# A change to a kernel

A Trainium2 kernel in raw Bass for eight cores. Each change is traced through the code before it is run; then its result is given, and at the end why.

## The inputs

From the reference program:

~~~python
kernel_name = 'mk_decoder_postln_d2_seqx_r8_bf7d46'
~~~

The reference program's inputs, by name, type and shape, before any split over the cores:

~~~text
x: float32 [32, 128, 128]
ctx_1024: float32 [32, 128, 128]
fside_BxSx4_0: float32 [32, 128, 4]
L0_attn_Wq: float32 [128, 128]
L0_attn_bq: float32 [128]
L0_attn_Wk: float32 [32, 128]
L0_attn_bk: float32 [32]
L0_attn_Wv: float32 [32, 128]
L0_attn_bv: float32 [32]
L0_attn_Wo: float32 [128, 128]
L0_attn_bo: float32 [128]
L0_xattn_Wq: float32 [128, 1024]
L0_xattn_Wk: float32 [128, 1024]
L0_xattn_Wv: float32 [128, 1024]
L0_xattn_Wo: float32 [1024, 128]
L0_ffn_switch_w: float32 [128, 8]
L0_ffn_switch_b: float32 [8]
L0_ffn_w1: float32 [8, 128, 512]
L0_ffn_b1: float32 [8, 512]
L0_ffn_w2: float32 [8, 512, 128]
L0_ffn_b2: float32 [8, 128]
L1_attn_w_qkv: float32 [3072, 128]
L1_attn_w_out: float32 [128, 1024]
L1_attn_b_out: float32 [128]
L1_xattn_Wq: float32 [1024, 128]
L1_xattn_bq: float32 [1024]
L1_xattn_Wk: float32 [1024, 128]
L1_xattn_bk: float32 [1024]
L1_xattn_Wv: float32 [1024, 128]
L1_xattn_bv: float32 [1024]
L1_xattn_Wo: float32 [128, 1024]
L1_xattn_bo: float32 [128]
L1_xattn_Wg: float32 [16, 8]
L1_xattn_bg: float32 [16]
L1_ffn_router_w: float32 [128, 8]
L1_ffn_router_b: float32 [8]
L1_ffn_w1: float32 [8, 128, 512]
L1_ffn_b1: float32 [8, 512]
L1_ffn_w2: float32 [8, 512, 128]
L1_ffn_b2: float32 [8, 128]
~~~

## The kernel

This version passes the check below. Parts that the changes do not touch are left out, as marked.

~~~python
from contextlib import ExitStack
import numpy as np
import concourse.bass as bass
from concourse import mybir
F32 = mybir.dt.float32
BF16 = mybir.dt.bfloat16
F32R = mybir.dt.float32r
I32 = mybir.dt.int32
NO_SIGN = 0x7FFFFFFF
ALU = mybir.AluOpType
ACT = mybir.ActivationFunctionType
AX = mybir.AxisListType
NCORES = 8
NB = 32 // NCORES
S = 128
D = 128
# ... lines 17 to 19 left out
E = 8
F = 512
FC = F // 128
HB = 2
HALVES = NB // HB
TB = HB * S
# ... lines 26 to 63 left out
class Core:
    def __init__(self, nc, stack, dram):
        self.nc, self.stack, self.dram = nc, stack, dram
# ... lines 67 to 69 left out
        self.stored = self.sem("outputs_stored")
        self.bank = [stack.enter_context(nc.psum_tensor(f"bank{i}", [128, 512], F32)) for i in range(8)]
        self.x_all = self.sb("x_all", [128, NB * D])
        self.xT_all = self.sb("xT_all", [128, NB * S])
        self.cT_all = self.sb("cT_all", [128, NB * S])
        self.logits_all = self.sb("logits_all", [128, NB * E])
        self.ident = self.sb("ident", [128, 128])
        self.half_power = self.sb("half_power", [128, HB])
        self.eps_tile = self.sb("eps_tile", [128, HB])
# ... lines 79 to 107 left out
    def sem(self, name):
        if name not in self.sems:
            self.sems[name] = self.nc.alloc_semaphore(name)
        return self.sems[name]
    def wait_apart(self, v, sem, value):
        v.wait_ge(sem, value)
        v.tensor_copy(self.dve_mark[:, :], self.eps_tile[:, 0:1])
# ... lines 115 to 123 left out
    for bank in banks:
# ... lines 125 to 129 left out
class Geometry:
# ... lines 131 to 137 left out
        self.core, self.dram, self.emb = core, core.dram, emb
# ... lines 139 to 163 left out
    def load(self, sp):
        sp.dma_start(self.boxes, self.dram["boxes_wide"]).then_inc(self.s_in, 16)
# ... lines 166 to 179 left out
    def gpsimd(self, pool):
        K = self.K
        def prepare():
# ... lines 183 to 185 left out
            pool.tensor_tensor(self.size_j, hi_j, lo_j, ALU.subtract).then_inc(self.s_pre, 1)
            pool.wait_ge(self.s_pre, 1)
            pool.tensor_scalar(self.size, self.size, 1.0, 1.0, ALU.mult, ALU.add)
            pool.tensor_scalar(self.size_j, self.size_j, 1.0, 1.0, ALU.mult, ALU.add).then_inc(self.s_pre, 1)
            pool.tensor_tensor(lo[0:K], lo[0:K], hi[0:K], ALU.add)
            pool.tensor_tensor(lo_j[0:K], lo_j[0:K], hi_j[0:K], ALU.add).then_inc(self.s_pre, 1)
            pool.wait_ge(self.s_pre, 3)
            pool.tensor_scalar(lo[0:K], lo[0:K], 0.5, 0.0, ALU.mult, ALU.add)
            pool.tensor_scalar(lo_j[0:K], lo_j[0:K], 0.5, 0.0, ALU.mult, ALU.add).then_inc(self.s_pre, 1)
# ... lines 195 to 198 left out
    def vector(self, v):
        K, pos = self.K, self.pos
        def distance(q):
# ... lines 202 to 207 left out
            v.tensor_tensor(t, t, self.grid(self.size, q, 0, K), ALU.mult).then_inc(self.s_dist, 1)
# ... lines 209 to 214 left out
        def difference(q):
            v.wait_ge(self.s_log, 1)
            v.tensor_tensor(self.by_pairs(pos, q, K, 128), self.grid(self.lo, q, K, 128),
                            self.columns(self.lo_j, q, K, 128), ALU.subtract).then_inc(self.s_diff, 1)
        def angle(q, part):
            t, m, n = self.pair(pos, q), self.turns, 5 * q
            if part == 0:
                v.wait_ge(self.s_log, 2)
                v.wait_ge(self.s_diff, q + 1)
                v.tensor_scalar(t, t, 100.0, None, ALU.mult).then_inc(self.s_ang, 1)
                v.wait_ge(self.s_ang, n + 1)
                v.tensor_scalar(m, t, float(1 / (2 * np.pi)), MAGIC, ALU.mult, ALU.add).then_inc(self.s_ang, 1)
            elif part == 1:
                v.wait_ge(self.s_ang, n + 2)
                v.tensor_scalar(m, m, MAGIC, None, ALU.subtract).then_inc(self.s_ang, 1)
# ... lines 230 to 278 left out
class Tail:
    def __init__(self, core, st, name, bank, bias=None, router=None, x_ready=None, b0=0, done=0):
        self.core, self.bank, self.bias, self.router, self.x_ready = core, bank, bias, router, x_ready
# ... lines 282 to 285 left out
        self.stats = sb("stats", [128, 6])
        self.mv = sb("mv", [128, 2])
        self.vpe = sb("vpe", [128, 1])
        self.rstd = sb("rstd", [128, 1])
        sem = lambda n: core.sem(f"{name}_{n}")
# ... lines 291 to 302 left out
    def tokens(self, t, b):
        return t[:, (b % NB) * 128:(b % NB + 1) * 128]
    def residual(self, v, b):
# ... lines 306 to 313 left out
        if self.bias is not None:
            v.tensor_tensor(self.res[:, :], self.res[:, :], self.bias, ALU.add).then_inc(self.res_step, 1)
            v.wait_ge(self.res_step, n + 2)
        v.bn_stats(self.stats[:, :], self.res[:, :]).then_inc(self.res_step, 1)
        self.core.wait_apart(v, self.res_step, n + self.steps - 1)
        v.bn_aggr(self.mv[:, :], self.stats[:, :]).then_inc(self.res_step, 1)
# ... lines 320 to 326 left out
    def normalise(self, v, b):
        v.wait_ge(self.rstd_ready, b + 1)
        v.tensor_scalar(self.tokens(self.core.x_all, b), self.res[:, :], self.mv[:, 0:1], self.rstd[:, 0:1],
                        ALU.subtract, ALU.mult).then_inc(self.xn_ready, 1)
    def turn_x(self, pe, b, bank):
        pe.wait_ge(self.xn_ready, b + 1)
        pe.transpose(bank, self.tokens(self.core.x_all, b), self.core.ident[:, :]).then_inc(self.x_turned, 1)
    def move_xT(self, act, b, bank):
        act.wait_ge(self.x_turned, b + 1)
        act.activation(self.tokens(self.core.xT_all, b), bank, ACT.Copy).then_inc(self.x_moved, 1)
# ... lines 337 to 340 left out
    def move_logits(self, v, b):
        v.wait_ge(self.logits_ready, b + 1)
        lb = b % NB
        v.tensor_tensor(self.core.logits_all[:, lb * E:(lb + 1) * E], self.bank[:, S:S + E], self.router[1],
                        ALU.add).then_inc(self.logits_moved, 1)
# ... lines 346 to 351 left out
def rope_phase(core, st, scratch):
    dram = core.dram
    HD, VW = 8, 32
    sb = lambda n, shape: core.sb(f"rope_{n}", shape, stack=st)
    sem = lambda n: core.sem(f"rope_{n}")
# ... lines 357 to 370 left out
    out_w = sb("out_w", [128, 2 * D])
    wo, bias = out_w[:, 0:D], out_w[:, D:2 * D]
# ... lines 373 to 379 left out
    s_w = sem("weights_loaded")
# ... lines 381 to 391 left out
    s_pT = sem("probsT_ready")
    s_ctx = sem("context_ready")
    s_raw = sem("raw_context_moved")
    s_back = sem("raw_context_turned")
    s_inv = sem("sums_inverted")
    s_norm = sem("context_scaled")
    s_cT = sem("context_turned")
    s_cTm = sem("contextT_ready")
    X_LOADS = 2
# ... lines 401 to 411 stand in the diff
    def tensor(pe):
        def project(b, part):
# ... lines 414 to 423 stand in the diff
                    mm = pe.transpose(bank_j[1][:, r * S:(r + 1) * S],
                                      qpad[:, 4 * r:4 * r + 4, :].rearrange("p h d -> p (h d)"), core.ident[:, :])
                mm.then_inc(s_prj[1], 1)
                pe.wait_ge(s_mov[0], 2 * b + 1)
                pe.transpose(bank_j[0][:, 0:S], kpad[:, :, :].rearrange("p h d -> p (h d)"),
                             core.ident[:, :]).then_inc(s_prj[0], 1)
        def scores(b, i):
            t, par = HG * b + i, b % 2
            pe.wait_ge(s_mov[0], 2 * (b + 1))
# ... lines 433 to 437 left out
        def turn_probs(b, i):
# ... lines 439 to 442 left out
            for g in range(G):
                mm = pe.transpose(bank_p[:, g * S:(g + 1) * S], probs[:, i, g, :], core.ident[:, :])
            mm.then_inc(s_turn, 1)
        def weigh_values(b):
# ... lines 447 to 450 left out
            for g in range(G):
                mm = pe.matmul(bank_o[32 * g:32 * g + 32, :], val[:, b % 2, g, :],
                               probsT[:, g, :, :].rearrange("p i n -> p (i n)"), start=True, stop=True)
            mm.then_inc(s_ctx, 1)
        def turn_back(b):
# ... lines 456 to 458 left out
            for i in range(HG):
                mm = pe.transpose(bank_b[:, i * S:(i + 1) * S], raw[:, i, :], core.ident[:, :])
            mm.then_inc(s_back, 1)
        def turn_context(b):
            pe.wait_ge(s_norm, b + 1)
            pe.transpose(bank_b[:, 0:S], ctx[:, b % 2, :, :].rearrange("p h d -> p (h d)"),
                         core.ident[:, :]).then_inc(s_cT, 1)
        def project_out(b):
# ... lines 467 to 469 left out
            pe.matmul(bank_t[:, 0:D], ctxT[:, :], wo[:, :], start=True, stop=True).then_inc(tail.out_ready, 1)
# ... lines 471 to 477 left out
        def quarter(k, g):
            if k == -1:
                if g == 0:
                    pe.wait_ge(s_ones, 1)
                    warm(5)
                    pe.wait_ge(s_w, 16 * FIRST_LOADS)
# ... lines 484 to 509 left out
    def vector(v):
        def rotate(b):
            v.wait_ge(s_prj[0], 2 * b + 1)
            v.tensor_tensor(z[:, :], bank_j[0][:, 0:192], bqkv[:, :], ALU.add).then_inc(s_mov[0], 1)
# ... lines 514 to 521 left out
            v.tensor_tensor(zs3[:, :, 4:8], z3[:, :, 0:8:2], wide(sin, 4, 8), ALU.mult).then_inc(s_rope, 1)
# ... lines 523 to 527 left out
            v.tensor_tensor(kpad[:, :, 0:8], zc3[:, 16:20, :], zs3[:, 16:20, :], ALU.add).then_inc(s_pad, 1)
# ... lines 529 to 535 left out
        def shift(b, g):
# ... lines 537 to 543 left out
            v.tensor_tensor(shifted[:, g % 2, :, :], sc, top[:, g % 2, :].rearrange("p (h a) -> p h a", a=1)
                            .broadcast_to([128, HG, S]), ALU.subtract).then_inc(s_shift, 1)
        def scale_context(b):
# ... lines 547 to 551 left out
            v.tensor_tensor(ctx[:, b % 2, :, :].rearrange("p (g i) d -> p g i d", g=G),
                            o4[:, :, :, 0:HD], i4.broadcast_to([128, G, HG, HD]), ALU.mult).then_inc(s_norm, 1)
        def quarter(k, g):
            if k == -1:
                if g == 0:
# ... lines 557 to 562 left out
                    v.wait_ge(s_w, 16 * FIRST_LOADS)
# ... lines 564 to 643 left out
def cross_phase(core, st, layer, x_before, xT_before, router, emb=None, scratch=None):
    dram = core.dram
# ... lines 646 to 648 left out
    HD, CH, FILLS = 64, 8, 3
    SCALE = float(HD) ** -0.5
    sb = lambda n, shape, dt=F32: core.sb(f"cross{layer}_{n}", shape, dt, stack=st)
    sem = lambda n: core.sem(f"cross_{n}")
# ... lines 653 to 669 left out
    s_w = core.sem(f"cross{layer}_weights_loaded")
# ... lines 671 to 684 left out
    if boxes:
# ... lines 686 to 702 left out
        s_bias = sem("bias_step")
# ... lines 704 to 709 left out
    before = core.take_banks(
        1 + 3 * layer, bank0=(s_exp, G * BEND), bank1=(s_exp, G * BEND), bank2=(s_pT, G * BEND),
        bank4=(s_mov[1 if boxes else 0], FILLS * BEND), bank6=(tail.logits_moved, BEND),
        **(dict(bank7=(s_cTm, 2 * BEND), bank5=(s_gated, G * NB), bank3=(s_gated, G * NB)) if boxes
           else dict(bank3=(s_cTm, 2 * BEND), bank5=(s_mov[1], FILLS * BEND))))
# ... lines 715 to 718 left out
    def load(sp):
        for t, source in wl:
            sp.dma_start(t, source).then_inc(s_w, 16)
    def load_weights(sp):
        for t, n in zip((wq, wk, wv), "qkv"):
            sp.dma_start(t, dram[f"{w}_w{n}"]).then_inc(w_loaded[0], 16)
        sp.dma_start(wo, dram[w + "_wo"].rearrange("(c p) n -> p c n", p=128)).then_inc(w_loaded[0], 16)
# ... lines 726 to 734 left out
    def tensor(pe):
# ... lines 736 to 742 left out
        def project(b, part, banks):
# ... lines 744 to 748 left out
            for k in banks:
                fill(k, b, part)
                if part < 2:
                    wt = (wq, wk)[part]
                    source = (core.xT_all, core.cT_all)[part][:, c0:c0 + S]
                    for cc in range(4):
                        c = 4 * k + cc
                        mm = pe.matmul(bank_j(b, k)[:, cc * S:(cc + 1) * S], wt[:, c * 128:(c + 1) * 128], source,
                                       start=True, stop=True)
                else:
                    mm = pe.matmul(bank_j(b, k)[:, :], core.cT_all[:, c0:c0 + S], wv[:, k * 512:(k + 1) * 512],
                                   start=True, stop=True)
                mm.then_inc(s_prj[k], 1)
        def scores(b, g):
# ... lines 763 to 767 left out
            for i in range(HG):
                for odd in range(2):
                    h = head(g + odd, i)
                    c, r = h // 2, HD * (h % 2)
                    mm = pe.matmul(bank_s[odd][:, i * S:(i + 1) * S], qT[r:r + HD, par, c, :],
                                   kT[r:r + HD, par, c, :], start=True, stop=True)
                    if i == HG - 1:
                        mm.then_inc(s_scores, 1)
        def box_weights(b, g):
# ... lines 777 to 784 left out
            for X in range(2):
                pe.matmul(bank_g[X][:, :], ones[:, :], bg_wide[:, h0:h0 + 8, :].rearrange("p h n -> p (h n)"),
                          start=True, stop=False, skip_group_check=True)
                for j in range(4):
                    out = bank_g[X][:, :].rearrange("p (h n) -> p h n", h=8)
                    mm = pe.matmul(out[:, :, 16 * j:16 * j + 16], feats[:, par, 4 * X + j, :],
                                   wbox[:, h0:h0 + 8, :], start=False, stop=(j == 3), skip_group_check=True)
            mm.then_inc(s_box, 1)
        def turn_probs(b, g):
# ... lines 794 to 797 left out
            for i in range(HG):
                mm = pe.transpose(bank_p[:, i * S:(i + 1) * S], probs[:, g, i, :], core.ident[:, :])
            mm.then_inc(s_turn, 1)
        def weigh_values(b, half):
# ... lines 802 to 807 left out
            for cc in range(4):
                for odd in range(2):
                    h = 8 * half + 2 * cc + odd
                    mm = pe.matmul(bank_o[HD * odd:HD * odd + HD, cc * S:(cc + 1) * S], val[:, b % 2, h, :],
                                   probsT[:, h, :], start=True, stop=True)
            mm.then_inc(s_ctx, 1)
        def project_out(b):
# ... lines 815 to 817 left out
            elif boxes:
                pe.wait_ge(s_bias, 3)
            for c in range(CH):
                mm = pe.matmul(bank_t[:, 0:D], ctxT[:, c, :], wo[:, c, :], start=(c == 0), stop=(c == CH - 1))
            mm.then_inc(tail.out_ready, 1)
# ... lines 823 to 825 left out
        def fold_value_bias():
            pe.wait_ge(s_bias, 1)
            for c in range(CH):
                mm = pe.matmul(bank_t[:, 3 * D:4 * D], bv_wide[:, c, :], wo[:, c, :], start=(c == 0),
                               stop=(c == CH - 1))
            mm.then_inc(s_bias, 1)
        def quarter(k, g):
            b = B0 + k
            now, last, older = 0 <= k < NB, 0 <= k - 1 < NB, k >= 2
            if k <= -2:
                return
            if k == -1:
                if g == 0:
                    pe.wait_ge(s_w, 16 * len(wl))
# ... lines 840 to 880 left out
    def vector(v):
        def empty(b, part):
# ... lines 883 to 896 left out
            else:
                v.tensor_scalar(dst.rearrange("p c n -> p (c n)"), bank_j(b, 1)[:, :], (SCALE, 1.0)[part], None,
                                ALU.mult).then_inc(s_mov[1], 1)
        def gate(b, g):
# ... lines 901 to 910 left out
            v.tensor_reduce(sums[:, g, :], probs[:, g, :, :], AX.X, ALU.add).then_inc(s_sum, 1)
# ... lines 912 to 918 left out
        def normalise_probs(b, g):
# ... lines 920 to 927 left out
            v.tensor_tensor(probs[:, g, :, :], probs[:, g, :, :], inv[:, g, :].rearrange("p (h a) -> p h a", a=1)
                            .broadcast_to([128, HG, S]), ALU.mult).then_inc(s_norm, 1)
# ... lines 930 to 935 left out
        def split_box_bias():
            v.wait_ge(s_w, 16 * len(wl))
            v.tensor_scalar(bq[:, :], bq[:, :], SCALE, None, ALU.mult).then_inc(s_bq, 1)
# ... lines 939 to 954 left out
        def quarter(k, g):
            b = B0 + k
            now, last, older = 0 <= k < NB, 0 <= k - 1 < NB, k >= 2
# ... lines 958 to 961 left out
            if k == -2:
                if g == 1:
                    v.tensor_copy(bv_wide[:, :, :], bv[:, :].rearrange("p (c a) -> p c a", a=1)
                                  .broadcast_to([128, CH, 128])).then_inc(s_bias, 1)
                return
            if k == -1:
                if g == 0:
                    v.wait_ge(s_w, 16 * len(wl))
# ... lines 970 to 994 left out
            if boxes and (k, g) == (1, 2):
                v.wait_ge(s_bias, 2)
                v.tensor_tensor(bias[:, :], bias[:, :], bank_t[:, 3 * D:4 * D], ALU.add).then_inc(s_bias, 1)
# ... lines 998 to 1002 left out
    def scalar(act):
# ... lines 1004 to 1029 left out
        def exponentials(b, g):
# ... lines 1031 to 1034 left out
            for i in range(HG):
                at, minus_top = bank_s[g % 2][:, i * S:(i + 1) * S], top[:, g % 2, i:i + 1]
# ... lines 1037 to 1048 left out
        def quarter(k, g):
            b = B0 + k
            now, last, older = 0 <= k < NB, 0 <= k - 1 < NB, k >= 2
            if k <= -2:
                return
            if k == -1:
                if g == 0:
                    act.wait_ge(s_w, 16 * len(wl))
# ... lines 1057 to 1086 left out
class Experts:
    GATE_STEPS, GATE_EXP = (9, 18), (2, 8)
    def __init__(self, core):
        self.core = core
        sb, sem = core.sb, lambda n: core.sem("experts_" + n)
# ... lines 1092 to 1094 left out
        self.b1 = sb("experts_b1", [128, 2, E, FC])
        self.b2 = sb("experts_b2", [128, E * D])
        self.order = sb("experts_order", [128, E])
        self.hid = sb("experts_hidden", [128, 2, FC, TB])
        self.acc = sb("experts_acc", [128, 2, HB, D])
        self.gates = sb("experts_gates", [128, 2, HB, E])
        self.t_a = sb("experts_t_a", [128, HB, E])
        self.t_b = sb("experts_t_b", [128, HB, E])
        self.t_c = sb("experts_t_c", [128, HB, E])
        self.m_a = sb("experts_m_a", [128, HB])
        self.m_b = sb("experts_m_b", [128, HB])
        self.m_c = sb("experts_m_c", [128, HB])
        self.m_d = sb("experts_m_d", [128, HB])
        self.m_e = sb("experts_m_e", [128, HB])
        self.stats = sb("experts_stats", [128, HB, 6])
        self.mv = sb("experts_mv", [128, HB, 2])
        self.vpe = sb("experts_vpe", [128, HB])
        self.rstd = sb("experts_rstd", [128, HB])
# ... lines 1113 to 1119 left out
        self.s_gate = sem("gate_step")
        self.s_gexp = sem("gate_exp")
        self.s_b2 = sem("second_biases_loaded")
        self.s_h = sem("hidden_ready")
        self.s_a = sem("activated")
        self.s_y = sem("y_ready")
        self.s_bias = sem("bias_added")
        self.s_acc = sem("accumulated")
        self.s_norm = sem("norm_step")
# ... lines 1129 to 1134 stand in the diff
                .then_inc(self.s_small, 16)
        sp.dma_start(self.order[:, :], broadcast_rows(self.core.dram["order"], 128)).then_inc(self.s_small, 16)
    def load_b2(self, sp, layer):
        if layer > 0:
            sp.wait_ge(self.s_xn, HALVES * layer)
        sp.dma_start(self.b2[:, :], broadcast_rows(self.core.dram[f"f{layer}_b2"].rearrange("e d -> (e d)"), 128))\
            .then_inc(self.s_b2, 16)
    def load_w1(self, sp, layer, pair):
        sp.dma_start(self.w1[layer][:, 2 * pair:2 * pair + 2, :],
                     self.core.dram[f"f{layer}_w1"][2 * pair:2 * pair + 2].rearrange("e p f -> p e f"))\
            .then_inc(self.s_w1[layer], 16)
    def load_w2(self, sp, layer):
        if layer > 0:
            sp.wait_ge(self.s_y, E * HALVES * layer)
        for e in range(E):
            sp.dma_start(self.w2[:, e, :, :],
                         self.core.dram[f"f{layer}_w2"][e].rearrange("(c p) n -> p c n", p=128))\
                .then_inc(self.s_w2, 16)
    def split(self):
        def scalar(act):
            def quarter(k, g):
                if g == 1:
                    if k == 0:
                        act.wait_ge(self.s_w1[1], 16 * E // 2)
                        act.wait_ge(self.s_h, 2 * E * HALVES)
# ... lines 1160 to 1162 left out
        def gpsimd(pool):
            def quarter(k, g):
                if g == 2:
                    e = slice(2 * k, 2 * k + 2)
                    pool.wait_ge(self.s_w1h, k + 1)
                    pool.tensor_tensor(self.w1l[:, e, :], self.w1[1][:, e, :], self.w1h[:, e, :].bitcast(F32),
                                       ALU.subtract).then_inc(self.s_w1l, 1)
            return quarter
        return Phase(scalar=scalar, gpsimd=gpsimd)
    def layer(self, layer, tail, tail_batches):
        core = self.core
        top2 = layer == 1
        func = ACT.Relu if top2 else ACT.Gelu_apprx_tanh
        bank_h, at_y = core.bank[0:2], (3, 5) if top2 else (7,)
        STEPS = E * HALVES
        before = core.take_banks(2 + 3 * layer, bank0=(self.s_a, FC * STEPS * (layer + 1)),
                                 bank1=(self.s_acc, STEPS) if layer == 0 else (self.s_a, FC * STEPS * 2),
                                 **{f"bank{n}": (self.s_acc, STEPS * (layer + 1)) for n in at_y})
        def step_of(k, g):
            tile, e = HALVES * layer + k // 2, 4 * (k % 2) + g
            return tile, e, E * tile + e
        def tokens(t, tile):
            c0 = (tile % HALVES) * TB
            return t[:, c0:c0 + TB]
        def gate_steps(tile):
            return sum(HALVES * n for n in self.GATE_STEPS[:layer]) + (tile % HALVES) * self.GATE_STEPS[layer]
        def hidden_chunk(c):
            return bank_h[c // 2][:, (c % 2) * TB:(c % 2 + 1) * TB]
        def y_half(i):
# ... lines 1192 to 1197 stand in the diff
                    pe.wait_ge(self.s_w1l, e // 2 + 1)
                if e == 0 and top2:
                    pe.wait_ge(self.s_xl, tile - HALVES + 1)
                elif e == 0:
                    pe.wait_ge(tail.x_moved, tail_batches + HB * (tile % HALVES + 1))
                xh, xl = self.xh[:, tile % 2, :], self.xl[:, tile % 2, :]
                for half in range(2):
                    if i > 0:
                        pe.wait_ge(self.s_a, FC * (i - 1) + 2 * half + 2)
                    for c in (2 * half, 2 * half + 1):
                        cs = slice(c * 128, (c + 1) * 128)
                        if not top2:
                            mm = pe.matmul(hidden_chunk(c), self.w1[0][:, e, cs], tokens(core.xT_all, tile),
                                           start=True, stop=True)
                        else:
                            pe.matmul(hidden_chunk(c), self.w1h[:, e, cs], xh, start=True, stop=False)
                            pe.matmul(hidden_chunk(c), self.w1h[:, e, cs], xl, start=False, stop=False)
                            mm = pe.matmul(hidden_chunk(c), self.w1l[:, e, cs], xh, start=False, stop=True)
                    mm.then_inc(self.s_h, 1)
            def values(i):
                e = i % E
                pe.wait_ge(self.s_a, FC * (i + 1))
                if i >= len(at_y) and i != STEPS - 1:
# ... lines 1221 to 1229 stand in the diff
                if k == -1:
                    return
                if first:
                    pe.wait_ge(self.s_small, 16 * 3)
                    pe.wait_ge(self.s_w1[layer], 16 * E // 2)
                    pe.wait_ge(self.s_w2, 16 * E * (layer + 1))
                    claim(pe, before, 0, 1)
                    if not top2:
# ... lines 1238 to 1240 left out
                if first and top2:
                    claim(pe, before, *at_y)
                elif not first:
                    values(i - 1)
                if last:
                    values(i)
            return quarter
        def scalar(act):
            def high(tile):
                act.wait_ge(tail.x_moved, tail_batches + HB * (tile % HALVES + 1))
                act.activation(self.xh[:, tile % 2, :], tokens(core.xT_all, tile), ACT.Copy).then_inc(self.s_xh, 1)
            def exponentials(tile):
                act.wait_ge(self.s_gate, gate_steps(tile) + self.GATE_EXP[layer])
                if top2:
# ... lines 1255 to 1257 left out
            def quarter(k, g):
                tile, e, i = step_of(k, g)
                if k == -1:
                    if g == 3:
                        act.wait_ge(self.s_small, 16 * 3)
                        if top2:
# ... lines 1264 to 1281 left out
        def vector(v):
            def low(tile):
                v.wait_ge(self.s_xh, tile - HALVES + 1)
                v.tensor_tensor(self.xl[:, tile % 2, :], tokens(core.xT_all, tile),
                                self.xh[:, tile % 2, :].bitcast(F32), ALU.subtract).then_inc(self.s_xl, 1)
            def choose(tile, part):
# ... lines 1288 to 1293 left out
                gates = self.gates[:, tile % 2, :, :]
# ... lines 1295 to 1310 left out
                if part == 0:
                    v.wait_ge(tail.logits_moved, tail_batches + HB * (tile % HALVES + 1))
# ... lines 1313 to 1321 left out
                elif not top2:
                    v.wait_ge(self.s_gexp, tile + 1)
                    did(v.tensor_reduce(m_c[:, :], t_b[:, :, :], AX.X, ALU.add))
                    did(v.reciprocal(m_c[:, :], m_c[:, :]))
                    did(v.tensor_tensor(gates, gates, wide(m_c), ALU.mult))
                else:
                    first_of_largest(t_b[:, :, :], m_c, t_c[:, :, :])
                    v.wait_ge(self.s_gexp, tile + 1)
                    did(v.tensor_scalar(m_a[:, :], m_e[:, :], 1.0, None, ALU.add))
                    did(v.reciprocal(m_a[:, :], m_a[:, :]))
                    step(v.tensor_tensor(gates, gates, wide(m_a), ALU.mult))
                    did(v.tensor_tensor(m_b[:, :], m_e[:, :], m_a[:, :], ALU.mult))
                    did(v.tensor_tensor(t_c[:, :, :], t_c[:, :, :], wide(m_b), ALU.mult))
                    did(v.tensor_tensor(gates, gates, t_c[:, :, :], ALU.add))
            def add_bias(tile, e):
                if e == 0:
                    v.wait_ge(self.s_b2, 16 * (layer + 1))
                else:
                    v.wait_ge(self.s_acc, E * tile + e)
                for t in range(HB):
                    at = self.acc[:, tile % 2, t, :]
                    from_ = tokens(core.x_all, tile)[:, t * D:(t + 1) * D] if e == 0 else at
                    ins = v.scalar_tensor_tensor(out=at, in0=self.b2[:, e * D:(e + 1) * D],
                                                 scalar=self.gates[:, tile % 2, t, e:e + 1], in1=from_,
                                                 op0=ALU.mult, op1=ALU.add)
                ins.then_inc(self.s_bias, 1)
            def add_expert(i):
                e, tile = i % E, i // E
                add_bias(tile, e)
                v.wait_ge(self.s_y, i + 1)
                v.wait_ge(self.s_bias, i + 1)
                for t in range(HB):
                    at = self.acc[:, tile % 2, t, :]
                    ins = v.scalar_tensor_tensor(out=at, in0=y_half(i)[:, t * D:(t + 1) * D],
# ... lines 1356 to 1361 stand in the diff
                    ins = v.bn_stats(self.stats[:, t, :], self.acc[:, tile % 2, t, :])
                ins.then_inc(self.s_norm, 1)
                core.wait_apart(v, self.s_norm, 2 * tile + 1)
                for t in range(HB):
                    ins = v.bn_aggr(self.mv[:, t, :], self.stats[:, t, :])
                ins.then_inc(self.s_norm, 1)
                v.wait_ge(self.s_rs, tile + 1)
                for t in range(HB):
                    ins = v.tensor_scalar(tokens(core.x_all, tile)[:, t * D:(t + 1) * D],
                                          self.acc[:, tile % 2, t, :], self.mv[:, t, 0:1], self.rstd[:, t:t + 1],
                                          ALU.subtract, ALU.mult)
                ins.then_inc(self.s_xn, 1)
            def quarter(k, g):
                tile, e, i = step_of(k, g)
                first, last = i % STEPS == 0, i % STEPS == STEPS - 1
                if k == -1:
                    if g == 3:
                        v.wait_ge(self.s_small, 16 * 3)
                        if top2:
                            low(tile + 1)
                        choose(tile + 1, 0)
                    return
                if i % STEPS == 1:
                    choose(tile, 1)
                if e == E - 1 and not last and top2:
                    low(tile + 1)
                if not first:
                    add_expert(i - 1)
# ... lines 1390 to 1396 stand in the diff
                    choose(tile + 1, 0)
            return quarter
        def gpsimd(pool):
            def inverse_deviation(tile):
                pool.wait_ge(self.s_norm, 2 * tile + 2)
                pool.tensor_tensor(self.vpe[:, :], self.mv[:, :, 1], core.eps_tile[:, :], ALU.add)\
                    .then_inc(self.s_eps, 1)
# ... lines 1404 to 1417 stand in the diff
    dram = core.dram
    HD, CH = 64, 8
    PAIRS, COARSE = 48, 64
    WIDE = COARSE + S
    VW = HD + 4
    FILLS = 3
    sb = lambda n, shape, dt=F32: core.sb(f"levels_{n}", shape, dt, stack=st)
    sem = lambda n: core.sem(f"levels_{n}")
    bank_s, bank_j, bank_x = core.bank[2:4], core.bank[4:6], core.bank[6]
# ... lines 1427 to 1435 left out
    bias = sb("bias", [128, D])
# ... lines 1437 to 1447 left out
    s_w = sem("weights_loaded")
# ... lines 1449 to 1474 left out
    before = core.take_banks(3, bank0=(s_norm, G * NB), bank1=(s_norm, G * NB), bank2=(s_shift, 2 * NB),
                             bank3=(s_shift, 2 * NB), bank4=(s_mov[0], FILLS * NB), bank5=(s_mov[1], FILLS * NB),
                             bank6=(tail.x_moved, NB), bank7=(tail.res_step, tail.before(NB)))
    def heads(g):
        return [8 * (g % 2) + 2 * i + g // 2 for i in range(HG)]
    def load(sp):
        for t, source in wl:
            sp.dma_start(t, source).then_inc(s_w, 16)
    def load_weights(sp, projected, projected_out):
        for read in projected:
            sp.wait_ge(*read)
        for t, n in zip(core.att_w, "qkv"):
            sp.dma_start(t[:, :], dram[f"a1_w{n}"]).then_inc(core.lev_loaded, 16)
        sp.wait_ge(*projected_out)
        sp.dma_start(wo[:, :, :], dram["a1_wo"].rearrange("(c p) n -> p c n", p=128)).then_inc(core.lev_loaded, 16)
    def bank_to_store(copy, par, f):
        bank = bank_j[f % 2]
# ... lines 1492 to 1495 left out
    def tensor(pe):
        def turn_in(b):
# ... lines 1498 to 1500 left out
            pe.transpose(bank_x[:, (b % 2) * S:(b % 2 + 1) * S], core.x_all[:, b * D:(b + 1) * D],
                         core.ident[:, :]).then_inc(s_in, 1)
# ... lines 1503 to 1521 left out
        def coarse_scores(b, X):
            r, par = 64 * X, b % 2
            pe.wait_ge(s_pool, COARSE_STEPS * (b + 1))
            for c in range(CH):
                q, k = qT[r:r + 64, par, c, :], kT[r:r + 64, par, c, :]
                for j in range(3):
# ... lines 1528 to 1530 left out
                    mm = pe.matmul(out, q[:, q0:q0 + 32],
                                   pair_and_four(k, *((0, 48), (0, 56), (32, 48))[j]), start=True, stop=True)
            mm.then_inc(s_scores, 1)
        def project(b, *fills):
# ... lines 1535 to 1537 left out
            for f in fills:
# ... lines 1539 to 1541 left out
                if f < 4:
                    w = wq if f < 2 else wk
                    for cc in range(4):
                        c = 4 * k + cc
                        mm = pe.matmul(bank_j[k][:, cc * S:(cc + 1) * S], w[:, c * 128:(c + 1) * 128],
                                       xT_in[:, par, :], start=True, stop=True)
                else:
                    mm = pe.matmul(bank_j[k][:, :], xT_in[:, par, :], wv[:, k * 512:(k + 1) * 512],
                                   start=True, stop=True)
                mm.then_inc(s_prj[k], 1)
        def weigh_values(b, g):
            X = g // 2
# ... lines 1554 to 1560 left out
            for i, h in enumerate(heads(g)):
                mm = pe.matmul(bank_o[g % 2][:, i * VW:(i + 1) * VW], probsT[:, X, h // 2, :], val[:, b % 2, h, :],
                               start=True, stop=True)
            mm.then_inc(s_ctx, 1)
        def turn_context(b, half):
# ... lines 1566 to 1570 left out
            for c in range(4 * half, 4 * half + 4):
                mm = pe.transpose(bank_t[:, (c % 4) * S:(c % 4 + 1) * S],
                                  ctx[:, b % 2, :, :].rearrange("p h d -> p (h d)")[:, c * 128:(c + 1) * 128],
                                  core.ident[:, :])
            mm.then_inc(s_cT, 1)
        def project_out(b):
            pe.wait_ge(s_cTm, 2 * (b + 1))
            for c in range(CH):
                mm = pe.matmul(bank_t[:, 0:D], ctxT[:, c, :], wo[:, c, :], start=(c == 0), stop=(c == CH - 1))
            mm.then_inc(tail.out_ready, 1)
        def quarter(k, g):
# ... lines 1582 to 1584 left out
            if k == -1:
                if g == 1:
                    pe.wait_ge(s_w, 16 * len(wl))
# ... lines 1588 to 1742 left out
    def vector(v):
        def shift(b, X):
# ... lines 1745 to 1756 left out
            v.tensor_tensor(shifted[:, X, :, :], shifted[:, X, :, :],
                            top[:, X, :].rearrange("p (h a) -> p h a", a=1).broadcast_to([128, 16, 32]),
                            ALU.subtract).then_inc(s_shift, 1)
        def spread(b, X):
# ... lines 1761 to 1771 left out
            v.tensor_tensor(f4, f4, far.broadcast_to([96, 8, 8, 4]), ALU.add).then_inc(s_fine, 1)
# ... lines 1773 to 1776 left out
        def scale_context(b, X):
            n = 2 * b + X
            o3 = [bank_o[a][:, 0:HG * VW].rearrange("p (h d) -> p h d", d=VW) for a in range(2)]
            for a in range(2):
                v.wait_ge(s_ctx, G * b + 2 * X + a + 1)
                v.tensor_tensor(sums[:, a * HG:(a + 1) * HG, 0:4], o3[a][:, :, HD:VW],
                                level_w[:, :].rearrange("p (a q) -> p a q", a=1).broadcast_to([128, HG, 4]),
                                ALU.mult).then_inc(s_sum, 1)
            v.wait_ge(s_sum, 4 * n + 2)
            v.tensor_reduce(inv[:, :], sums[:, :, :], AX.X, ALU.add).then_inc(s_sum, 1)
# ... lines 1787 to 1789 left out
            for a in range(2):
                h0 = heads(2 * X + a)[0]
                v.tensor_tensor(ctx[:, b % 2, h0:h0 + 7:2, :], o3[a][:, :, 0:HD],
                                inv[:, a * HG:(a + 1) * HG].rearrange("p (h a) -> p h a", a=1)
                                .broadcast_to([128, HG, HD]), ALU.mult).then_inc(s_norm, 1)
        def quarter(k, g):
            if k == -2:
                return
            if k == -1:
                if g == 2:
                    v.wait_ge(s_w, 16 * len(wl))
# ... lines 1801 to 1842 left out
    def gpsimd(pool):
# ... lines 1844 to 1864 left out
        def quarter(k, g):
            if k == -2:
                if g == 0:
                    pool.wait_ge(s_w, 16 * len(wl))
# ... lines 1869 to 1899 left out
def decoder_kernel(nc, dram, out, emb):
    with ExitStack() as stack:
        core = Core(nc, stack, dram)
        experts = Experts(core)
# ... lines 1904 to 1910 left out
        cross1 = cross_phase(core, stack, 1, lambda b: (levels.tail.xn_ready, b - NB + 1),
                             lambda b: (levels.tail.x_moved, b - NB + 1), "f1_router", emb,
                             experts.hid[:, 0, :, :].rearrange("p c n -> p (c n)"))
        experts1 = experts.layer(1, cross1.tail, NB)
        phases = dict(rope=rope, cross0=cross0, experts0=experts0, levels=levels, cross1=cross1, experts1=experts1,
                      split1=experts.split(),
                      geometry=Phase(scalar=geometry.scalar, vector=geometry.vector, gpsimd=geometry.gpsimd))
        with nc.Block() as block:
            @block.sync
            def _(sp):
                rope.load(sp)
                rope.load_rest(sp)
                sp.dma_start(core.cT_all[:, :], dram["ctxT"]).then_inc(core.s_ctx, 16)
                experts.load_w1(sp, 0, 0)
                experts.load_w1(sp, 0, 1)
                cross0.load(sp)
                cross0.load_weights(sp)
                experts.load_small(sp)
                geometry.load(sp)
                experts.load_b2(sp, 0)
                experts.load_w2(sp, 0)
                experts.load_w1(sp, 0, 2)
                experts.load_w1(sp, 0, 3)
                cross1.load_weights(sp)
                for pair in range(E // 2):
                    experts.load_w1(sp, 1, pair)
                sp.wait_ge(rope.tail.x_moved, NB)
                levels.load(sp)
                cross1.load(sp)
                levels.load_weights(sp, cross0.projected, (cross0.tail.out_ready, NB))
                geometry.store(sp)
                sp.wait_ge(geometry.s_out, 32)
                cross1.load_feats(sp, 0)
                cross1.load_feats(sp, 1)
                experts.load_b2(sp, 1)
# ... lines 1946 to 1957 stand in the diff
            @block.scalar
            def _(act):
                run(phases, lambda p: p.scalar, act)
            @block.vector
            def _(v):
                run(phases, lambda p: p.vector, v)
            @block.gpsimd
            def _(pool):
                pool.memset(core.half_power[:, :], -0.5)
# ... lines 1967 to 1969 left out
                pool.memset(core.eps_tile[:, :], EPS).then_inc(core.started, 1)
# ... lines 1971 to 1979 left out
def constants():
    f = np.float32
    c = {"identity": np.eye(128, dtype=f)}
# ... lines 1983 to 1987 left out
    c["order"] = np.arange(E, 0, -1).astype(f)
# ... lines 1989 to 2045 left out
def kernel(**inputs):
# ... lines 2047 to 2050 left out
    for core in range(NCORES):
        mine = {k: np.asarray(v)[core * NB:(core + 1) * NB] if k in BATCHED else v for k, v in inputs.items()}
        per_core.append({"in_" + k: v for k, v in host_arrays(**mine).items()})
    dram = {k[3:]: nc.dram_tensor(k, v.shape, mybir.dt.from_np(v.dtype), kind="ExternalInput").ap()
# ... lines 2055 to 2060 left out
~~~

## The check

Each version is built for the chip and then run in the instruction-level simulator with its race detector on. The run must end, and the outputs must be finite and agree with the reference within bounds. A version can fail by a data race, a semaphore race, a deadlock, NaN or inf, wrong values, a read of memory that it has not written, or a refusal by the build. The simulator fills memory that was never written with NaN and refuses most reads of bytes that still belong to an earlier tile.

## Change 1, to the kernel above

~~~diff
--- before.py
+++ after.py
@@ -401,11 +401,13 @@
     tail = Tail(core, st, "rope", bank_t, bias[:, :], None, lambda b: (core.s_x, 16 * X_LOADS))
     core.take_banks(0, bank0=(s_shift, G * NB), bank1=(s_shift, G * NB), bank2=(s_pT, G * NB), bank3=(s_raw, NB),
                     bank4=(s_mov[0], 2 * NB), bank5=(s_mov[1], NB), bank6=(s_cTm, NB), bank7=(tail.x_moved, NB))
-    FIRST_LOADS = 3
+    FIRST_LOADS = 2
+    s_ident, s_xT = sem("identity_loaded"), sem("other_xT_loaded")
     def load(sp):
-        sp.dma_start(core.xT_all[:, :], dram["xT"]).then_inc(s_w, 16)
         sp.dma_start(first[:, :], dram["a0_first"]).then_inc(s_w, 16)
-        sp.dma_start(core.ident[:, :], dram["identity"]).then_inc(s_w, 16)
+        sp.dma_start(core.xT_all[:, 0:S], dram["xT"][:, 0:S]).then_inc(s_w, 16)
+        sp.dma_start(core.ident[:, :], dram["identity"]).then_inc(s_ident, 16)
+        sp.dma_start(core.xT_all[:, S:NB * S], dram["xT"][:, S:NB * S]).then_inc(s_xT, 16)
     def load_rest(sp):
         sp.dma_start(core.x_all[:, :], dram["x"]).then_inc(core.s_x, 16)
         sp.dma_start(out_w[:, :], dram["a0_out"]).then_inc(core.s_x, 16)
@@ -414,10 +416,12 @@
             if part == 0:
                 if b > 0:
                     pe.wait_ge(s_mov[0], 2 * b)
+                    pe.wait_ge(s_xT, 16)
                 pe.matmul(bank_j[0][:, 0:192], core.xT_all[:, b * S:(b + 1) * S], wqkv[:, :],
                           start=True, stop=True).then_inc(s_prj[0], 1)
             if part == 2:
                 pe.wait_ge(s_pad, b + 1)
+                pe.wait_ge(s_ident, 16)
                 if b > 0:
                     pe.wait_ge(s_mov[1], b)
                 for r in range(4):
@@ -1129,6 +1133,10 @@
         self.s_eps = sem("eps_added")
         self.s_rs = sem("rstd_ready")
         self.s_xn = sem("xn_ready")
+        self.s_fin = sem("last_sum_step")
+        self.s_feps = sem("last_eps_added")
+        self.s_frs = sem("last_rstd_ready")
+        self.s_fxn = sem("last_xn_ready")
     def load_small(self, sp):
         for layer in range(2):
             sp.dma_start(self.b1[:, layer, :, :].rearrange("p e c -> p (e c)"), self.core.dram[f"f{layer}_b1"])\
@@ -1192,6 +1200,10 @@
             if i == STEPS - 1:
                 return bank_h[1][:, 0:TB]
             return core.bank[at_y[i % len(at_y)]][:, (i % 2) * TB:(i % 2 + 1) * TB]
+        def y_of(i, t):
+            if t == HB - 1 and i == 2 * STEPS - 1:
+                return bank_h[0][:, 0:D]
+            return y_half(i)[:, t * D:(t + 1) * D]
         def tensor(pe):
             def hidden(tile, e, i):
                 if top2:
@@ -1221,9 +1233,10 @@
                     pe.wait_ge(self.s_acc, i + 1 - len(at_y))
                 for t in range(HB):
                     for c in range(FC):
-                        mm = pe.matmul(y_half(i)[:, t * D:(t + 1) * D], self.hid[:, i % 2, c, t * S:(t + 1) * S],
+                        mm = pe.matmul(y_of(i, t), self.hid[:, i % 2, c, t * S:(t + 1) * S],
                                        self.w2[:, e, c, :], start=(c == 0), stop=(c == FC - 1))
-                mm.then_inc(self.s_y, 1)
+                    if t == HB - 1 or top2 and i % STEPS == STEPS - 1:
+                        mm.then_inc(self.s_y, 1)
             def quarter(k, g):
                 tile, e, i = step_of(k, g)
                 first, last = i % STEPS == 0, i % STEPS == STEPS - 1
@@ -1356,6 +1369,25 @@
                                                  scalar=self.gates[:, tile % 2, t, e:e + 1], in1=at,
                                                  op0=ALU.mult, op1=ALU.add)
                 ins.then_inc(self.s_acc, 1)
+            def finish(i):
+                tile = i // E
+                add_bias(tile, i % E)
+                v.wait_ge(self.s_bias, i + 1)
+                for t in range(HB):
+                    at = self.acc[:, tile % 2, t, :]
+                    v.wait_ge(self.s_y, i + 1 + t)
+                    v.scalar_tensor_tensor(out=at, in0=y_of(i, t),
+                                           scalar=self.gates[:, tile % 2, t, i % E:i % E + 1], in1=at,
+                                           op0=ALU.mult, op1=ALU.add).then_inc(self.s_fin, 1)
+                    v.wait_ge(self.s_fin, 3 * t + 1)
+                    v.bn_stats(self.stats[:, t, :], at).then_inc(self.s_fin, 1)
+                    core.wait_apart(v, self.s_fin, 3 * t + 2)
+                    v.bn_aggr(self.mv[:, t, :], self.stats[:, t, :]).then_inc(self.s_fin, 1)
+                for t in range(HB):
+                    v.wait_ge(self.s_frs, t + 1)
+                    v.tensor_scalar(tokens(core.x_all, tile)[:, t * D:(t + 1) * D], self.acc[:, tile % 2, t, :],
+                                    self.mv[:, t, 0:1], self.rstd[:, t:t + 1], ALU.subtract, ALU.mult)\
+                        .then_inc(self.s_fxn, 1)
             def normalise(tile):
                 v.wait_ge(self.s_acc, E * (tile + 1))
                 for t in range(HB):
@@ -1390,7 +1422,9 @@
                 if e == 0 and not first:
                     choose(tile, 1)
                     normalise(tile - 1)
-                if last:
+                if last and top2:
+                    finish(i)
+                elif last:
                     add_expert(i)
                     normalise(tile)
                 elif e == E - 1:
@@ -1404,14 +1438,24 @@
                 pool.wait_ge(self.s_eps, tile + 1)
                 pool.tensor_tensor(self.rstd[:, :], self.vpe[:, :], core.half_power[:, :], ALU.pow)\
                     .then_inc(self.s_rs, 1)
+            def last_inverse_deviation(t):
+                pool.wait_ge(self.s_fin, 3 * t + 3)
+                pool.tensor_tensor(self.vpe[:, t:t + 1], self.mv[:, t, 1:2], core.eps_tile[:, 0:1], ALU.add)\
+                    .then_inc(self.s_feps, 1)
+                pool.wait_ge(self.s_feps, t + 1)
+                pool.tensor_tensor(self.rstd[:, t:t + 1], self.vpe[:, t:t + 1], core.half_power[:, 0:1], ALU.pow)\
+                    .then_inc(self.s_frs, 1)
             def quarter(k, g):
                 tile, e, i = step_of(k, g)
                 if k == -1:
                     return
                 if e == 0 and i % STEPS > 0:
                     inverse_deviation(tile - 1)
-                if i % STEPS == STEPS - 1:
+                if i % STEPS == STEPS - 1 and not top2:
                     inverse_deviation(tile)
+                elif i % STEPS == STEPS - 1:
+                    for t in range(HB):
+                        last_inverse_deviation(t)
             return quarter
         return Phase(tensor, scalar, vector, gpsimd)
 def levels_phase(core, st, x_before):
@@ -1946,12 +1990,15 @@
                 cross1.load_feats(sp, 2)
                 experts.load_w2(sp, 1)
                 cross1.load_feats(sp, 3)
-                for h in range(HALVES):
-                    sp.wait_ge(experts.s_xn, HALVES + h + 1)
-                    sp.dma_start(out[h * HB:(h + 1) * HB, :, :].rearrange("b p n -> p b n"),
-                                 core.x_all[:, h * TB:(h + 1) * TB].rearrange("p (b n) -> p b n", b=HB))\
-                        .then_inc(core.stored, 16)
-                sp.wait_ge(core.stored, 16 * HALVES)
+                sp.wait_ge(experts.s_xn, 2 * HALVES - 1)
+                sp.dma_start(out[0:NB - HB, :, :].rearrange("b p n -> p b n"),
+                             core.x_all[:, 0:(NB - HB) * D].rearrange("p (b n) -> p b n", b=NB - HB))\
+                    .then_inc(core.stored, 16)
+                for t in range(HB):
+                    b = NB - HB + t
+                    sp.wait_ge(experts.s_fxn, t + 1)
+                    sp.dma_start(out[b, :, :], core.x_all[:, b * D:(b + 1) * D]).then_inc(core.stored, 16)
+                sp.wait_ge(core.stored, 16 * (1 + HB))
             @block.tensor
             def _(pe):
                 run(phases, lambda p: p.tensor, pe)
~~~

### Trace

1. The hunks, in order.
- Rope loads: `FIRST_LOADS` goes 3 to 2. New semaphores `s_ident` and `s_xT`; the `xT` load splits into columns 0:128 and 128:512, and identity leaves `s_w`.
- Rope `project`: new waits on `s_xT` (part 0, b > 0) and `s_ident` (part 2).
- Experts: semaphores `s_fin`, `s_feps`, `s_frs`, `s_fxn`.
- `y_of(i, t)`: puts t = 1 of i = 31 in bank 0, columns 0:128.
- `values`: uses `y_of`, and `s_y` gets one more increment at i = 31.
- Vector: `finish(i)` replaces `add_expert` and `normalise` at the last step of layer 1; touches `acc`, `stats`, `mv`, `x_all`.
- Pool: `last_inverse_deviation(t)` on `vpe`, `rstd` columns.
- Sync: three stores instead of two, with new waits.

2. Rope loads. Does the count on `s_w` agree? `load` now increments `s_w` twice: `first` and `xT[:, 0:S]`, total 32. The printed waits are `s_w, 16 * FIRST_LOADS` = 32 on PE and Vector at k = -1, g = 0. `load_rest` uses only `core.s_x`, twice, matching `X_LOADS = 2`. The Trainium skill's DMA page says that only the full count proves landing when DMAs share a semaphore; 32 is the full count. Waits in left-out rope lines on `s_w` cannot be checked.

3. Who reads `xT_all` before the rest has landed? `project(0, 0)` reads columns 0:128, covered by `s_w`. `project(1, 0)` reads 128:256, after `pe.wait_ge(s_xT, 16)`; b = 3 reads 384:512, the same wait. The two DMA destinations are disjoint. The ACT write in `move_xT` for token block 0 covers columns 0:128 only, disjoint from the second DMA. For block 1 it follows `x_turned`, incremented by a transpose issued on PE after the `s_xT` wait, on the dependency chain from projection 1. Closed.

4. Who reads `ident`? Every printed reader is a PE transpose. In rope the first are the q and k transposes in part 2, after `pe.wait_ge(s_ident, 16)` at b = 0. Probability and context transposes follow from those results on the same in-order engine. `warm(5)` stands before the old `s_w` wait in the passing version, gated by `s_ones`, so it did not depend on the identity load. Closed.

5. Constants: NB = 4, HB = 2, HALVES = 2, E = 8, STEPS = 16, FC = 4. Layer 1 has tiles 2 and 3, i from 16 to 31. `y_of` diverts only t = 1, i = 31. At i = 15 `y_half` gives bank 1 for both t; at i = 24 bank 3 as before. At i = 31, t = 0 goes to bank 5, columns 256:384.

6. Is bank 0 free for t = 1? `hidden_chunk(0)` and `(1)` fill bank 0 for step 31, and ACT must have read them. `values(31)` opens with `pe.wait_ge(self.s_a, FC * (i + 1))` = 128, the whole kernel's count of activations (`FC * STEPS * 2`). Thus no activation still reads bank 0, and no hidden matmul follows, as `values(i)` under `last` is PE's final call in that quarter. The four accumulating matmuls begin with `start=(c == 0)`, clearing only bank 0. Closed.

7. Is bank 5 free for t = 0? Step 29 used bank 5; `pe.wait_ge(self.s_acc, i + 1 - len(at_y))` = 30 means `add_expert(29)` has finished. During t = 0 the Vector engine may read bank 3 for step 30, a different bank. While Vector reads bank 5 for t = 0, PE writes bank 0 for t = 1. The PSUM page makes two engines on one bank and quadrant an error; here the banks differ, and that is what `y_of` secures. PE is not writing bank 5 after its t = 0 increment.

8. `s_y` counts. Layer 0, i = 15: `top2` false, one increment. i = 16: one, to 17. i = 30: to 31. i = 31: t = 0 gives 32, t = 1 gives 33. `finish` waits `i + 1 + t` = 32, 33. The tensor engine page states that matmuls complete in program order, so 32 cannot be met by t = 1 first. `load_w2(1)` waits 16, unchanged. Closed.

9. `finish(31)` by hand. `add_expert(30)` precedes it in the same quarter and leaves `s_acc` = 31. `add_bias(3, 7)` waits `E * tile + e` = 31, met, and increments `s_bias` to 32; the next wait is 32.
- t = 0: accumulate, `s_fin` 1, wait 1; `bn_stats` to 2; `wait_apart` 2; `bn_aggr` to 3.
- t = 1: accumulate to 4, wait 4; stats to 5, wait 5; aggregate to 6.
Each read after write on the Vector engine has its semaphore. The accumulate takes one PSUM tensor input and one SBUF input, which is legal.

10. Does anyone still want the increments that vanished? `s_acc` stops at 31. Its value 32 stands in `take_banks` for banks 3 and 5, which a later phase would claim; `experts1` is index 5, and no printed phase uses a higher index. `normalise(3)`, which waited 32, is not called. `s_norm` stops at 6, `s_eps` and `s_rs` at 3, `s_xn` at 3. Their highest printed waits are: `inverse_deviation(2)` on `s_norm` 6 and `s_eps` 3, `normalise(2)` on `s_rs` 3, the first store on `s_xn` 3. All are met.

11. Pool. t = 0 waits `s_fin` 3, reads `mv[:, 0, 1:2]`, writes `vpe[:, 0:1]`, `s_feps` 1, wait 1, writes `rstd[:, 0:1]`, `s_frs` 1. t = 1: waits 6, 2, gives 2. The wait on `s_feps` also covers the warning that consecutive Pool instructions are not a barrier among cores. All operands are SBUF, [128, 1]. Could `rstd` still be read for tile 2? `normalise(2)` runs on Vector at i = 24, far ahead of the `s_fin` increments in Vector's strict FIFO. `mv[:, 1, :]` written by Vector meanwhile is disjoint from `mv[:, 0, 1]`. Closed.

12. Does the final scale deadlock? Vector waits `s_frs` 1 and 2 only after issuing both aggregates, so Pool can reach both. The waits also carry `mv` visibility, since Pool waited on the aggregate. Tokens of tile 3 start at column 256, so t writes 256 + 128t, and `s_fxn` becomes 1, 2.

13. Stores. `s_xn` ≥ 3 means tile 2 done, columns 0:256, batches 0 and 1: `(NB - HB) * D` = 256, `b=NB - HB` = 2, matching `out[0:2]`. b = 2 reads 256:384 after `s_fxn` 1; b = 3 reads 384:512 after 2. Shapes are [128, 128] on both sides. `core.stored` receives 3 × 16 = 48 = `16 * (1 + HB)`. Every output row is written once.

14. Resources: no tensor is added; six semaphores are. The total is not visible because lines are left out; the Trainium skill gives 256 per core.

15. No fault found. The riskiest new access is the t = 1 output in bank 0; `pe.wait_ge(self.s_a, FC * (i + 1))` closes it, and the split bank keeps Vector's read of bank 5 apart from PE. The forecast is a pass, with the remaining doubt in unseen rope lines and the semaphore total.

Verdict before the run: it passes the check (chance of passing: 90 in 100).

### Result

The version passed the check. It also gave the right result on a Trainium2 chip.

## Why change 1 passed

A near version failed with a data race:

~~~text
PsumBankConflict: PSUM bank conflict (core 0): DVE READ(bank5) and the earlier PE WRITE(bank5) both use PSUM bank 5, partitions 0-31, and nothing orders them: the earlier instruction is PE instruction #2091 and engine DVE is only synchronized with PE instructions through #2087.
Prior Instruction I-2999 :  PE Matmult out=[dt.float32@bank5_set+384:[[512, 128], [1, 128]]] in=[dt.float32@experts_w2_set+3968:[[4096, 128], [1, 128]], dt.float32@experts_hidden_set+1920:[[2048, 128], [1, 128]]] start_tensor_calc=False stop_tensor_calc=True tile_size=(128, 128) tile_position=(0, 0)  update:S[experts_y_ready]++1
[cut]
~~~

From that version to this one:

~~~diff
--- before.py
+++ after.py
@@ -1201,4 +1201,8 @@
                 return bank_h[1][:, 0:TB]
             return core.bank[at_y[i % len(at_y)]][:, (i % 2) * TB:(i % 2 + 1) * TB]
+        def y_of(i, t):
+            if t == HB - 1 and i == 2 * STEPS - 1:
+                return bank_h[0][:, 0:D]
+            return y_half(i)[:, t * D:(t + 1) * D]
         def tensor(pe):
             def hidden(tile, e, i):
@@ -1230,5 +1234,5 @@
                 for t in range(HB):
                     for c in range(FC):
-                        mm = pe.matmul(y_half(i)[:, t * D:(t + 1) * D], self.hid[:, i % 2, c, t * S:(t + 1) * S],
+                        mm = pe.matmul(y_of(i, t), self.hid[:, i % 2, c, t * S:(t + 1) * S],
                                        self.w2[:, e, c, :], start=(c == 0), stop=(c == FC - 1))
                     if t == HB - 1 or top2 and i % STEPS == STEPS - 1:
@@ -1373,5 +1377,5 @@
                     at = self.acc[:, tile % 2, t, :]
                     v.wait_ge(self.s_y, i + 1 + t)
-                    v.scalar_tensor_tensor(out=at, in0=y_half(i)[:, t * D:(t + 1) * D],
+                    v.scalar_tensor_tensor(out=at, in0=y_of(i, t),
                                            scalar=self.gates[:, tile % 2, t, i % E:i % E + 1], in1=at,
                                            op0=ALU.mult, op1=ALU.add).then_inc(self.s_fin, 1)
~~~

The easiest place to break is the new early read in `finish(31)`. It waits for `s_y` 32, which the last t = 0 matmul posts, and Vector then reads PSUM while PE is still issuing the t = 1 group.

`y_half(31)` is bank 5, columns 256:512, so both halves would share one bank. The line `return bank_h[0][:, 0:D]` in `y_of` moves t = 1 to bank 0.

The near version used `y_half` in both places. Its message names a PE write to bank 5 at `bank5_set+384`, with `experts_w2_set+3968` (e = 7, c = 3) and `experts_hidden_set+1920` (slot 1, c = 3, t = 1). That is the last t = 1 matmul of step 31. DVE was synchronized only through #2087, four instructions before #2091, which matches the t = 0 increment. The DVE read is therefore the t = 0 read in `finish`.

The deciding rule is in the message and on the Trainium skill's PSUM page: disjoint columns do not separate two engines in one bank and quadrant.

Bank 0 is free by then: `values` waits for `s_a` 128, after the activations have read the hidden chunks. The t = 1 read waits for `s_y` 33. The near version was not run on the chip.

The trace in hindsight. Step 7 decided it: it names the collision that the near version met and the bank split that prevents it. Step 6 supplies the other half, `FC * (i + 1)` = 128, so bank 0 has been emptied. Step 8's counts of 32 and 33 fit the message. Step 6 takes the activation total from `FC * STEPS * 2`, since the Scalar increments are left out. Step 4 infers that `warm(5)` needs no identity, with its body left out; step 2 could not see every rope wait. The pass settles those doubts and step 14's semaphore total for the simulator, and the correct chip result is separate evidence for the chip.

To carry over. When a change lets Vector read the first part of a PSUM result while PE still writes a later part, check that the two parts lie in different banks (or quadrants), and that the later part's new bank has been emptied before PE writes it.
